# A change to a kernel

A Trainium2 kernel in Tile. Each change is traced through the code before it is run; then its result is given, and at the end why.

## The inputs

From the reference program:

~~~python
kernel_name = 'mk_gnn_ffn_d1_gnn_r8_42f988'
_drawn_inputs = setup_inputs
def setup_inputs(seed: int=0):
    np.random.seed(seed)
    _w = jnp.asarray
    def _rec_inputs():
        import jax
        import jax.numpy as jnp
        _gk = jax.random.key(seed)
        x = -0.0006008 + 1.001 * jax.random.normal(jax.random.fold_in(_gk, 1), (6250, 256), jnp.float32)
        src = jax.random.randint(jax.random.fold_in(_gk, 2), (100000,), 0, 6250, jnp.int32)
        dst = jax.random.randint(jax.random.fold_in(_gk, 3), (100000,), 0, 6250, jnp.int32)
        _o = jnp.argsort(dst, stable=True)
        src = src[_o]
        dst = dst[_o]
        return (x, src, dst)
    x, src, dst = _rec_inputs()
    def _L0_gnn_setup():
        import jax, jax.numpy as jnp
        import numpy as np
        N_NODES = 1250
        key = jax.random.key(seed)
        k1, k2, k3, k4 = jax.random.split(key, 4)
        h = jax.random.normal(k1, (N_NODES, 256), dtype=jnp.float32)
        edge_index = jax.random.randint(k2, (2, 40000), 0, N_NODES, dtype=jnp.int64)
        W = jax.random.normal(k3, (256, 512), dtype=jnp.float32) * (1.0 / np.sqrt(512.0))
        b = jax.random.normal(k4, (256,), dtype=jnp.float32) * 0.01
        return {'h': h, 'edge_index': edge_index, 'W': W, 'b': b}
    _L0_gnn_all = _L0_gnn_setup()
    _L0_gnn_in = {k: v for k, v in _L0_gnn_all.items() if k in ('W', 'b')}
    del _L0_gnn_all
    def _L0_ffn_setup():
        import jax, jax.numpy as jnp
        import numpy as np
        E = 8
        K = 2
        D = 256
        H = 512
        DOUT = 256
        EPS = 1e-05
        key = jax.random.key(seed)
        ks = jax.random.split(key, 9)
        s = 0.02
        return {'x': jax.random.normal(ks[0], (4, 1024, D), jnp.float32), 'gamma': 1.0 + 0.05 * jax.random.normal(ks[1], (D,), jnp.float32), 'beta': 0.05 * jax.random.normal(ks[2], (D,), jnp.float32), 'Wr': 0.01 * jax.random.normal(ks[3], (D, E), jnp.float32), 'br': jnp.zeros((E,), jnp.float32), 'W1': s * jax.random.normal(ks[4], (E, D, H), jnp.float32), 'b1': s * jax.random.normal(ks[5], (E, H), jnp.float32), 'W2': s * jax.random.normal(ks[6], (E, H, DOUT), jnp.float32), 'b2': s * jax.random.normal(ks[7], (E, DOUT), jnp.float32)}
    _L0_ffn_all = _L0_ffn_setup()
    _L0_ffn_in = {k: v for k, v in _L0_ffn_all.items() if k in ('gamma', 'beta', 'Wr', 'br', 'W1', 'b1', 'W2', 'b2')}
    del _L0_ffn_all
    return {'x': x, 'src': src, 'dst': dst, 'L0_gnn_W': _L0_gnn_in['W'], 'L0_gnn_b': _L0_gnn_in['b'], 'L0_ffn_gamma': _L0_ffn_in['gamma'], 'L0_ffn_beta': _L0_ffn_in['beta'], 'L0_ffn_Wr': _L0_ffn_in['Wr'], 'L0_ffn_br': _L0_ffn_in['br'], 'L0_ffn_W1': _L0_ffn_in['W1'], 'L0_ffn_b1': _L0_ffn_in['b1'], 'L0_ffn_W2': _L0_ffn_in['W2'], 'L0_ffn_b2': _L0_ffn_in['b2']}
def setup_inputs(seed=0):
    import zlib
    import numpy as np
    out = dict(_drawn_inputs(seed))
    spreads = {'L0_ffn_br': (0.0, 0.1)}
    factors = {'L0_gnn_b': 7.441,
     'L0_ffn_gamma': 7.443,
     'L0_ffn_beta': 6.444,
     'L0_ffn_b1': 8.0,
     'L0_ffn_b2': 5.237}
    for name, (base, spread) in spreads.items():
        noise = np.random.default_rng([zlib.crc32(name.encode()), seed]).standard_normal(out[name].shape)
        drawn = base * np.exp(spread * noise) if base else spread * noise
        out[name] = jnp.asarray(drawn.astype(out[name].dtype))
    for name, factor in factors.items():
        out[name] = (out[name] * factor).astype(out[name].dtype)
    return out
~~~

## The kernel

This version passes the check below. Parts that the changes do not touch are left out, as marked.

~~~python
from contextlib import ExitStack
import concourse.bass as bass
import concourse.tile as tile
from concourse import mybir
from concourse.masks import make_identity
# ... lines 6 to 11 stand in the diff
PSUM = bass.MemoryType.PSUM
DRAM = bass.MemoryType.DRAM
ET = mybir.EngineType
P = 128
EPS = 1e-5
C = 14
TB = 4
UB = 2
CW = 4
CAP = 64
# ... lines 22 to 28 stand in the diff
                   wr, br, w1, b1, w2, b2, out):
    nc = tc.nc
    N, D = x.shape
    NX, H = w1.shape[0], w1.shape[2]
    KD, KH = D // P, H // P
    NT = -(-N // P)
    TAIL = N - (NT - 1) * P
    EW = C * P
    W = src.shape[1]
    DZ = D + NX
    DA = DZ + 1
    HR = NT * P
# ... lines 41 to 48 left out
    for n, tiles in BATCHES:
        B = Group()
        B.first, B.n, B.tiles = sum(b.n for b in batches), n, tiles
        B.at = HS + XS * sum(b.tiles for b in batches)
        B.row = batches[-1].end_row if batches else 0
        B.more_row = B.row + n * NX * SH
        B.end_row = B.more_row + XS * tiles
        B.left = n * NX * SH // (2 * P) + tiles
        batches.append(B)
    const = ctx.enter_context(tc.tile_pool(name="const", bufs=1))
# ... lines 59 to 65 stand in the diff
    AR = -(-(N + EW) // P)
    x1_d = dram.tile([N + P, D], F32, name="x1_d")
    PR = CAP * D // 4
    plan_d = dram.tile([-(-(N + P) // PR) * PR, 4], F32, name="plan_d")
    acc_d = dram.tile([AR * P, DA], F32, name="acc_d")
    ident = const.tile([P, P], F32, name="ident")
    make_identity(nc, ident)
    ones = const.tile([P, P], F32, name="ones")
    nc.vector.memset(ones, 1.0)
    before = const.tile([P, NX, NX], F32, name="before")
    cols = ps.tile([P, 2 * P], F32, name="cols", bufs=1)
    lane = const.tile([P, 1], F32, name="lane")
    col = cols[:, :P]
    upper = const.tile([P, P], F32, name="upper")
    fast_pools = ctx.enter_context(ExitStack())
    edges = fast_pools.enter_context(tc.tile_pool(name="edges", bufs=1))
    rstd_x = edges.tile([P, NT], F32, name="rstd_x")
    u_pools = fast_pools.enter_context(ExitStack())
    u_pool = u_pools.enter_context(tc.tile_pool(name="u", bufs=2))
    x_t = u_pool.tile([P, NT, KD, P], F32, name="x_t", bufs=1)
    gc = u_pool.tile([P, 2 * KD, DZ + NX], F32, name="gc", bufs=1)
    early_pools = ctx.enter_context(ExitStack())
    early = early_pools.enter_context(tc.tile_pool(name="early", bufs=2, side="right"))
    br_sb = const.tile([P, NX], F32, name="br_sb")
    gamma_sb = const.tile([P, KD], F32, name="gamma_sb")
    beta_sb = const.tile([P, KD], F32, name="beta_sb")
    wr_sb = const.tile([P, KD, NX], F32, name="wr_sb")
    gw_sb = early.tile([P, 2 * KD, DZ], F32, name="gw_sb", bufs=1)
    gw_rows = early.tile([P, KD, 2 * D], F32, name="gw_rows", bufs=1)
    gb_p = early.tile([P, KD], F32, name="gb_p", bufs=1)
# ... lines 96 to 105 left out
    order = ctx.enter_context(ExitStack())
    order.enter_context(tc.manual_schedule(engines={ET.PE, ET.SP, ET.Pool, ET.DVE, ET.Activation}))
    ej = early.tile([P, NX, NX], I32, name="ej", bufs=1)
    nc.gpsimd.iota(ej, pattern=[[-1, NX], [1, NX]], base=0, channel_multiplier=0)
    coli = early.tile([P, 2 * P], I32, name="coli", bufs=1)
    nc.gpsimd.iota(coli, pattern=[[1, 2 * P]], base=0, channel_multiplier=0)
    lanei = early.tile([P, 1], I32, name="lanei", bufs=1)
# ... lines 113 to 123 stand in the diff
        nc.vector.tensor_scalar(upper, col, lane, None, op0=ALU.is_gt)
    def root(a, n, width):
        r = small.tile([P, width], F32, name="root")
        nc.scalar.activation(r[:, :n], a[:, :n], AF.Sqrt)
        return r
    def rsqrt(y, a, r, n, width):
        nc.vector.reciprocal(y[:, :n], r[:, :n])
# ... lines 131 to 133 left out
        nc.vector.tensor_scalar(t[:, :n], t[:, :n], -0.5, 1.5, op0=ALU.mult, op1=ALU.add)
        nc.vector.tensor_mul(y[:, :n], y[:, :n], t[:, :n])
    def statistics(mv, t):
        st = small.tile([P, 6], F32, name="st")
        nc.vector.bn_stats(st, t)
        nc.vector.bn_aggr(mv, st)
    def load_x(pool, name, t0, n, width, bufs):
        full = n - 1 if t0 + n == NT and TAIL < P else n
        xt = pool.tile([P, width, D], F32, name=name, bufs=bufs)
        if full < n:
            nc.vector.memset(xt[:, full, :], 0.0)
            nc.sync.dma_start(xt[:TAIL, full, :], x[(t0 + full) * P:N, :])
        step = 1 if t0 == 0 and width == TB else TB
        for i in range(0, full, step):
            m = min(step, full - i)
            nc.sync.dma_start(xt[:, i:i + m, :],
                              x[(t0 + i) * P:(t0 + i + m) * P, :].rearrange("(t p) d -> p t d", p=P))
        return xt
    def rows_of(d, t0, n):
        return d[t0 * P:(t0 + n) * P, :].rearrange("(t p) d -> p t d", p=P)
    rc = const.tile([P, KD, NX], F32, name="rc")
    router_b = const.tile([P, NX], F32, name="router_b")
    gb_r = const.tile([P, NX], F32, name="gb_r")
    def router_weights():
        wg = early.tile([P, KD, NX], F32, name="wg", bufs=1)
        for k in range(KD):
            nc.vector.tensor_scalar(wg[:, k, :], wr_sb[:, k, :], gamma_sb[:, k:k + 1], None, op0=ALU.mult)
        pr = ps.tile([P, NX], F32, name="py", bufs=1)
        for k in range(KD):
            nc.tensor.matmul(pr, ones, wg[:, k, :], start=(k == 0), stop=(k == KD - 1))
        for k in range(KD):
            nc.vector.scalar_tensor_tensor(rc[:, k, :], pr, -1.0 / D, wg[:, k, :], op0=ALU.mult, op1=ALU.add)
    def router_columns(h):
        pr = ps.tile([P, KD, NX], F32, name="py", bufs=1)
# ... lines 168 to 172 left out
    def router_biases():
        wide = early.tile([P, 2, KD, P], F32, name="wide_b", bufs=1)
        nc.vector.tensor_copy(wide[:, 0], gb_p[:, :, None].to_broadcast([P, KD, P]))
        nc.vector.tensor_copy(wide[:, 1], beta_sb[:, :, None].to_broadcast([P, KD, P]))
        return wide
    def add_biases(wide):
        pr = ps.tile([P, 2, NX], F32, name="py", bufs=1)
# ... lines 180 to 183 left out
        nc.vector.tensor_tensor(router_b, pr[:, 1, :], br_sb, op=ALU.add)
    def center_weights(h):
        pc = ps.tile([P, DZ], F32, name="pm")
        for k in range(KD):
            nc.tensor.matmul(pc, ones, gw_sb[:, h * KD + k, :], start=(k == 0), stop=(k == KD - 1))
        for k in range(KD):
            nc.vector.scalar_tensor_tensor(gc[:, h * KD + k, :DZ], pc, -1.0 / D, gw_sb[:, h * KD + k, :],
                                           op0=ALU.mult, op1=ALU.add)
            if h == 0:
                nc.vector.tensor_copy(gc[:, k, DZ:], rc[:, k, :])
    def product(t, h):
        n = DZ if h else DZ + NX
        pz = ps.tile([P, n], F32, name=("ph", "pm")[t % 2])
        for k in range(KD):
            nc.tensor.matmul(pz, x_t[:, t, k, :], gc[:, h * KD + k, :n], start=(k == 0), stop=(k == KD - 1))
        return pz
    def z_statistics(A, some):
        if A.mv is None:
            A.mv = small.tile([P, 2 * TB, 2], F32, name="mv", bufs=2)
        for i in some:
            t = A.first + i
            statistics(A.mv[:, i, :], xts[t - t % TB][:, t % TB, :])
    def z_deviations(A):
        a = small.tile([P, 2 * TB], F32, name="var_eps")
        nc.vector.tensor_scalar(a[:, :A.n], A.mv[:, :A.n, 1], EPS, None, op0=ALU.add)
# ... lines 209 to 240 stand in the diff
    def gather_raw():
# ... lines 242 to 248 stand in the diff
        nc.sync.dma_start(follow, dst_next)
        return follow
    def check_order(follow, i):
        some = slice(i * W // 2, (i + 1) * W // 2)
        down = u_pool.tile([P, W // 2, C], F32, name="down", bufs=1)
        nc.vector.tensor_tensor(down, dst_i[:, some], follow[:, some], op=ALU.is_gt)
        nc.vector.reduce_max(wrong[:, i:i + 1], down.rearrange("p g c -> p (g c)"), axis=AX.X)
    start_i = edges.tile([1, W], I32, name="start_i")
    span_i = edges.tile([1, W], I32, name="span_i")
    bases = edges.tile([P, 2, W + 1], F32, name="bases")
    token = edges.tile([P, W], F32, name="token")
    tail_i = edges.tile([P, 1], I32, name="tail_i")
    wrongs = const.tile([1, 1], F32, name="wrongs")
    def place_windows():
        rows = early.tile([1, 2, W + 1], F32, name="rows", bufs=1)
        nc.vector.tensor_copy(rows[:, 0, :W], dst_i[0:1, :, 0])
        nc.vector.memset(rows[:, 0, 0:1], 0.0)
        nc.vector.memset(rows[:, 0, W:], float(N))
        nc.vector.memset(rows[:, 1, W:], 0.0)
        nc.vector.tensor_tensor(rows[:, 1, :W], rows[:, 0, 1:], rows[:, 0, :W], op=ALU.subtract)
        furthest = early.tile([1, W], F32, name="furthest", bufs=1)
        nc.vector.tensor_scalar(furthest, cols[0:1, :W], float(P - 1), float(N - P), op0=ALU.mult, op1=ALU.min)
        nc.vector.memset(furthest[:, W - 1:], float(N))
        nc.vector.tensor_tensor(start_i, rows[:, 0, :W], furthest, op=ALU.min)
        nc.vector.tensor_scalar(span_i, rows[:, 1, :W], 0.0, float(P - 1), op0=ALU.max, op1=ALU.min)
        return rows
    def spread_windows(rows):
        pb = ps.tile([P, 2, W + 1], F32, name="py", bufs=1)
        nc.tensor.matmul(pb, ones[0:1, :], rows, start=True, stop=True)
        nc.vector.tensor_copy(bases, pb)
    def place_rows():
        nc.vector.tensor_scalar(token, bases[:, 1, :W], lane, None, op0=ALU.is_gt)
        tail_f = early.tile([P, 1], F32, name="tail_f", bufs=1)
        nc.vector.tensor_tensor(tail_f, bases[:, 0, W - 1:W], lane, op=ALU.add)
        nc.vector.tensor_scalar(tail_f, tail_f, float(N - 1), None, op0=ALU.min)
        nc.vector.tensor_copy(tail_i, tail_f)
    def check_windows():
        wide = early.tile([P, W], F32, name="wide", bufs=1)
        nc.vector.tensor_scalar(wide[:, :W - 1], bases[:, 1, :W - 1], float(P - 1), None, op0=ALU.is_gt)
        nc.vector.tensor_scalar(wide[:, W - 1:], bases[:, 1, W - 1:W], float(P), None, op0=ALU.is_gt)
        late = early.tile([P, W], F32, name="late", bufs=1)
        nc.vector.tensor_scalar(late, cols[:, :W], N / W, -float(LATE), op0=ALU.mult, op1=ALU.add)
        nc.vector.tensor_tensor(late, late, bases[:, 0, :W], op=ALU.is_gt)
        nc.vector.tensor_add(wide, wide, late)
        wide_any = early.tile([P, 1], F32, name="wide_any", bufs=1)
        nc.vector.reduce_sum(wide_any, wide, axis=AX.X)
        nc.vector.scalar_tensor_tensor(wrong[:, 2:3], bases[:, 0, W - 2:W - 1], float(N - P), wide_any,
                                       op0=ALU.is_gt, op1=ALU.add)
    def sum_wrongs():
        pw = ps.tile([1, 3], F32, name="py", bufs=1)
        nc.tensor.matmul(pw, ones[:, 0:1], wrong, start=True, stop=True)
        nc.vector.reduce_sum(wrongs, pw, axis=AX.X)
    def u_stages():
        def load(B):
            B.x = load_x(u_pool, "xu", B.first, B.n, UB, 4)
        def one(B):
            B.ut = u_pool.tile([P, UB, DZ], F32, name="u_t", bufs=3)
            nc.vector.tensor_tensor(B.ut[:, :B.n, :D], B.x[:, :B.n, :],
                                    gb_sb[:, None, :].to_broadcast([P, B.n, D]), op=ALU.add)
        def two(B):
            for i in range(B.n):
                t = B.first + i
                pu = product(t, 0)
                nc.vector.tensor_tensor(B.ut[:, i, D:], pu[:, DZ:], gb_r, op=ALU.add)
                nc.vector.scalar_tensor_tensor(B.ut[:, i, :], pu[:, :DZ], rstd_x[:, t:t + 1], B.ut[:, i, :],
                                               op0=ALU.mult, op1=ALU.add)
        def put(B):
            nc.sync.dma_start(rows_of(u_d, B.first, B.n), B.ut[:, :B.n, :])
        pairs = []
        for t0 in range(0, NT, UB):
            B = Group()
            B.first, B.n = t0, min(UB, NT - t0)
            pairs.append(B)
# ... lines 322 to 332 left out
    blocks = list(range(0, NT, TB))
    mvs, xts = {}, {}
    def load_block(t0):
        n = min(TB, NT - t0)
        xts[t0] = load_x(early, "xt", t0, n, TB, 6)
        nc.sync.dma_start(x_t[:, t0:t0 + n], x_cols[:, t0:t0 + n])
    for t0 in blocks[:4]:
        load_block(t0)
    load_edges()
    gb_sb = u_pool.tile([P, D], F32, name="gb_sb", bufs=1)
    nc.sync.dma_start(gb_sb, bass.AP(tensor=gb.tensor, offset=gb.offset, ap=[[0, P], [1, D]]))
    placed_rows = []
    def some(f, g, first, n):
        return lambda: f(range(g * C + first, g * C + min(first + n, C)))
    wide_b = []
    steps = [[constants], [lambda: placed_rows.append(place_windows())], [lambda: router_columns(0)],
             [lambda: spread_windows(placed_rows[0])], [lambda: wide_b.append(router_biases())],
# ... lines 350 to 355 left out
    ahead, t0 = [], 0
    while t0 < NT:
        A = Group()
        A.first, A.n, A.mv = t0, min(TB if t0 < 2 * TB else 2 * TB, NT - t0), None
        pieces = [lambda A=A, i=i: z_statistics(A, range(i, min(i + 2, A.n))) for i in range(0, A.n, 2)]
        last = pieces.pop()
        pieces.append(lambda A=A, last=last: (last(), z_deviations(A)))
        if t0 == 0:
            for f in pieces:
                f()
        else:
            ahead += pieces
        t0 += A.n
    for t0 in blocks:
        if t0 + 4 * TB in blocks:
            load_block(t0 + 4 * TB)
# ... lines 372 to 377 stand in the diff
    scale_raw(range(C))
    u_tasks = u_stages()
    follow = load_follow()
    zero = u_pool.tile([CAP, D], F32, name="zero", bufs=1)
    nc.vector.memset(zero, 0.0)
    early_pools.close()
    b1_sb = const.tile([P, NX, KH], F32, name="b1_sb")
    b2_sb = const.tile([P, NX, D], F32, name="b2_sb")
    def all_rows(row, dims):
        return bass.AP(tensor=row.tensor, offset=row.offset, ap=[[0, P], *dims])
# ... lines 388 to 400 left out
    def variances(G):
        n = G.n
        G.a = small.tile([P, CW], F32, name="var_eps4")
        nc.vector.tensor_scalar(G.a[:, :n], G.mv[:, :n, 1], 1.0 + EPS, EPS * EPS, op0=ALU.mult, op1=ALU.add)
    def norms(G, work):
        n = G.n
        y = G.scale = small.tile([P, CW], F32, name="rstd")
        rsqrt(y, G.a, G.root, n, CW)
        G.xn = []
        for i in range(n):
            xn = work.tile([P, D], F32, name="xn", bufs=min(n, CW))
            nc.vector.tensor_scalar(xn, G.x1[i][:, :D], G.mv[:, i, 0:1], y[:, i:i + 1],
                                    op0=ALU.subtract, op1=ALU.mult)
            G.xn.append(xn)
    def roots(G):
        G.root = root(G.a, G.n, CW)
    def logits(G):
        n = G.n
        lg = G.lg = small.tile([P, CW, NX], F32, name="lg", bufs=2)
        for i in range(n):
            nc.vector.scalar_tensor_tensor(lg[:, i, :], G.x1[i][:, D:], G.scale[:, i:i + 1], router_b,
                                           op0=ALU.mult, op1=ALU.add)
    def route(G, work):
# ... lines 424 to 427 left out
        nc.vector.tensor_tensor(less[:, :n], lg[:, :n], top[:, :n, None].to_broadcast([P, n, NX]),
                                op=ALU.subtract)
        G.less = less
        other = lg[:, :n, None, :].to_broadcast([P, n, NX, NX])
        own = lg[:, :n, :, None].to_broadcast([P, n, NX, NX])
        ahead = small.tile([P, CW, NX, NX], F32, name="ahead", bufs=1)
        nc.vector.tensor_tensor(ahead[:, :n], other, own, op=ALU.is_equal)
        nc.vector.tensor_tensor(ahead[:, :n], ahead[:, :n],
                                before[:, None, :, :].to_broadcast([P, n, NX, NX]), op=ALU.mult)
# ... lines 437 to 439 left out
        G.rank = work.tile([P, CW, NX], F32, name="rank", bufs=2)
# ... lines 441 to 444 left out
    def weigh(G, work):
        n = G.n
        nc.vector.scalar_tensor_tensor(G.ex[:, :n], G.rank[:, :n], 2.0, G.ex[:, :n],
                                       op0=ALU.is_lt, op1=ALU.mult)
        total = small.tile([P, CW], F32, name="wsum")
        nc.vector.reduce_sum(total[:, :n], G.ex[:, :n], axis=AX.X)
        nc.vector.reciprocal(total[:, :n], total[:, :n])
        G.w = work.tile([P, CW, NX], F32, name="w", bufs=GB)
        nc.vector.tensor_tensor(G.w[:, :n], G.ex[:, :n], total[:, :n, None].to_broadcast([P, n, NX]),
# ... lines 454 to 459 stand in the diff
        r = nc.values_load(start_i[0:1, g:g + 1], engines=(ET.SP,), min_val=0, max_val=N - P if g < W - 1 else N,
                           skip_runtime_bounds_check_because="clamped to it")
# ... lines 462 to 482 stand in the diff
    def turn_raw_sums(V):
        pt = ps.tile([P, KD, P], F32, name="pm")
        for k in range(KD):
            nc.tensor.transpose(pt[:, k, :], V.raw[:, k * P:(k + 1) * P], ident)
        V.raw_t = work.tile([P, KD, P], F32, name="raw_t", bufs=1)
        nc.scalar.activation(V.raw_t, pt, AF.Copy)
    def multiply_raw_sums(V):
        for k in range(KD):
# ... lines 491 to 500 stand in the diff
    def share_row(V):
        if V.g < W - 1:
            r = nc.values_load(span_i[0:1, V.g:V.g + 1], engines=(ET.SP,), min_val=0, max_val=P - 1,
                               skip_runtime_bounds_check_because="clamped to it")
            V.row = work.tile([1, DA], F32, name="row", bufs=1)
            nc.sync.dma_start(V.row, sums_d[V.g % 2][bass.ds(r, 1), :])
    def load_u(V):
        if V.g < W - 1:
            V.x1 = work.tile([P, DZ], F32, name="x1", bufs=CW)
            nc.sync.dma_start(V.x1, u_d[window_rows(V.g), :])
        else:
            V.x1 = u_last
    u_last = edges.tile([P, DZ], F32, name="u_last")
    def load_last():
        nc.gpsimd.indirect_dma_start(
            out=u_last, out_offset=None, in_=u_d[:, :],
# ... lines 517 to 523 stand in the diff
    def choices(G):
        n = G.n
        both = G.both = small.tile([P, 2, CW, NX], F32, name="both", bufs=2)
        nc.vector.scalar_tensor_tensor(both[:, 0], G.rank, 2.0,
                                       token[:, G.first:G.first + n, None].to_broadcast([P, n, NX]),
                                       op0=ALU.is_lt, op1=ALU.mult)
        less = small.tile([P, CW, NX, NX], F32, name="ahead", bufs=1)
        nc.vector.tensor_tensor(less, both[:, 0, :, None, :].to_broadcast([P, n, NX, NX]),
                                before[:, None, :, :].to_broadcast([P, n, NX, NX]), op=ALU.mult)
        nc.vector.reduce_sum(both[:, 1], less, axis=AX.X)
    def count_tokens(G, K):
        n, both = G.n, G.both
        pc = ps.tile([P, 3, CW, NX], F32, name="pm")
        nc.tensor.matmul(pc[:, 0:2], ones, both, start=True, stop=True)
        nc.tensor.matmul(pc[:, 2], upper, both[:, 0], start=True, stop=True)
        nc.vector.tensor_copy(K.count, pc[0:1, 0:2])
        place = work.tile([P, CW, NX], F32, name="place", bufs=GB)
        nc.vector.scalar_tensor_tensor(place, pc[:, 2], 1.0, both[:, 0], op0=ALU.add, op1=ALU.mult)
        G.place = place
        q = small.tile([P, CW, NX], F32, name="q", bufs=2)
        nc.vector.tensor_tensor(q, both[:, 0], pc[:, 1], op=ALU.mult)
# ... lines 545 to 550 left out
        nc.vector.tensor_scalar(q2, q2, -1.0, None, op0=ALU.add)
    def one_hot_slots(G, i):
        to = work.tile([P, 2 * P], F32, name="to", bufs=3)
        nc.vector.tensor_scalar(to, cols, G.to[:, 0, i:i + 1], None, op0=ALU.is_equal)
        nc.vector.scalar_tensor_tensor(to, cols, G.to[:, 1, i:i + 1], to, op0=ALU.is_equal, op1=ALU.add)
        G.one_hot[i] = to
    def sort_tokens(G, i):
        px = ps.tile([P, KD, 2 * P], F32, name="pm")
        for k in range(KD):
            nc.tensor.matmul(px[:, k, :], G.xn[i][:, k * P:(k + 1) * P], G.one_hot[i], start=True, stop=True)
        for k in range(KD):
            at = (i * KD + k) * 2 * P
            nc.scalar.activation(xs[:, at:at + 2 * P], px[:, k, :], AF.Identity,
                                 bias=beta_sb[:, k:k + 1], scale=gamma_sb[:, k:k + 1])
    for i, B in enumerate(batches):
        B.end = edges.tile([1, NX], F32, name=f"end{i}")
        B.limit = edges.tile([1, NX], F32, name=f"limit{i}")
        B.of = edges.tile([1, B.tiles], F32, name=f"of{i}")
        B.used = edges.tile([1, 1], F32, name=f"used{i}")
        for state in (B.end, B.limit, B.of, B.used):
            nc.vector.memset(state, 0.0)
    def share_runs(K):
# ... lines 573 to 575 left out
        nc.vector.tensor_tensor(part, K.count_e[:, :, None, :].to_broadcast([1, NX, CW, CW]),
                                before[0:1, None, :CW, :CW].to_broadcast([1, NX, CW, CW]), op=ALU.mult)
# ... lines 578 to 585 left out
    def place_rest(K):
        B = K.batch
        rest = K.rest = small.tile([1, NX], F32, name="rest", bufs=1)
        nc.vector.reduce_sum(rest, K.count_e, axis=AX.X)
        nc.vector.tensor_tensor(rest, rest, K.kept, op=ALU.subtract)
# ... lines 591 to 594 left out
        nc.vector.tensor_tensor(lower8, before[0:1], need[:, None, :].to_broadcast([1, NX, NX]), op=ALU.mult)
        tile_of = K.tile_of = small.tile([1, NX], F32, name="tile_of", bufs=1)
        nc.vector.reduce_sum(tile_of, lower8, axis=AX.X)
        nc.vector.tensor_scalar(tile_of, tile_of, B.used, None, op0=ALU.add)
# ... lines 599 to 602 left out
        for state, ahead, to in ((B.end, 0.0, K.rest_at), (B.limit, float(P), B.limit)):
            step = small.tile([1, NX], F32, name="step", bufs=1)
            nc.vector.scalar_tensor_tensor(step, at, ahead, state, op0=ALU.add, op1=ALU.subtract)
# ... lines 606 to 608 left out
    def place_runs(K):
        B, runs = K.batch, K.runs_f
        shift = small.tile([1, NX], F32, name="shift", bufs=1)
        nc.vector.scalar_tensor_tensor(shift, K.rest_at, float(B.at - K.at), K.kept, op0=ALU.add, op1=ALU.subtract)
        nc.vector.scalar_tensor_tensor(shift, cols[0:1, :NX], -float(SH), shift, op0=ALU.mult, op1=ALU.add)
        at = small.tile([1, NX, CW], F32, name="within", bufs=1)
        nc.vector.tensor_tensor(at, K.over, shift[:, :, None].to_broadcast([1, NX, CW]), op=ALU.mult)
        nc.vector.tensor_add(at, at, runs[:, :, :, 0])
        nc.vector.scalar_tensor_tensor(at, cols[0:1, :NX, None].to_broadcast([1, NX, CW]), float(SH), at,
                                       op0=ALU.mult, op1=ALU.add)
        K.row_f = work.tile([1, NX, CW], F32, name="row_f")
        nc.vector.scalar_tensor_tensor(K.row_f, K.over, float(B.more_row - K.row - (B.at - K.at)), at,
                                       op0=ALU.mult, op1=ALU.add)
        nc.vector.tensor_scalar(runs[:, :, :, 0], at, float(K.at), float(K.last), op0=ALU.add, op1=ALU.min)
# ... lines 623 to 625 left out
    def tile_experts(K):
# ... lines 627 to 636 left out
        high = small.tile([1, 3], F32, name="high", bufs=1)
# ... lines 638 to 646 left out
    def find_rows(K):
# ... lines 648 to 652 left out
        row = small.tile([P, CW, NX], F32, name="q", bufs=2)
        nc.vector.scalar_tensor_tensor(row, G.place, float(K.row - 1), pr.rearrange("p e j -> p j e"),
                                       op0=ALU.add, op1=ALU.add)
        nc.vector.scalar_tensor_tensor(row, G.place, 0.0, row, op0=ALU.is_gt, op1=ALU.mult)
# ... lines 657 to 679 left out
    def copy_runs(K, e):
        if e == 0:
            assert K.index < 2 or Ks[K.index - 2].left == 0
        lowest = min(K.at, K.batch.at)
# ... lines 684 to 686 left out
        for j in range(CW):
            to_at = nc.s_assert_within(v[2 * j], lowest, K.last,
# ... lines 689 to 694 left out
            nc.scalar.activation(xe[:, :, bass.ds(to_at, CAP)], src[:, :, bass.ds(src_at, CAP)], AF.Copy)
# ... lines 696 to 701 left out
    def expert_stages(K):
        B = K.batch
        def hidden(U, h):
            if h == 0:
                U.hid = slots.tile([P, KH, 2 * P], F32, name="hid")
            ph = ps.tile([P, KH // 2, 2 * P], F32, name="ph")
# ... lines 708 to 719 left out
        def result(U, h):
            if h == 0:
                U.py = ps.tile([P, 2, D], F32, name="py", bufs=1)
# ... lines 723 to 725 left out
            if h == 1:
                ys = slots.tile([P, 2, D], F32, name="rows", bufs=3)
                nc.vector.tensor_tensor(ys, U.py, b2_sb[:, U.e:U.e + 2, :], op=ALU.add)
                at = K.row + U.e * SH
                nc.sync.dma_start(y_d[at:at + 2 * P, :].rearrange("(t p) d -> p t d", p=P), ys)
                K.left -= 1
                B.left -= 1
        items = []
        for e in range(0, NX, 2):
            U = Group()
            U.e = e
            items.append([[(2.0, lambda U=U, h=h: hidden(U, h)) for h in range(2)],
                          [(1.75, lambda U=U, h=h: result(U, h)) for h in range(2)]])
        K.left = len(items)
        return in_turn(items, K)
    def more_stages(B):
        def one(T):
# ... lines 743 to 748 left out
            ph = ps.tile([P, H], F32, name="ph")
# ... lines 750 to 753 left out
            T.pre = slots.tile([P, H], F32, name="rows", bufs=3)
            nc.vector.tensor_copy(T.pre, ph)
        def two(T):
            pt = ps.tile([P, KH, P], F32, name="ph")
# ... lines 758 to 763 left out
        def three(T):
            py = ps.tile([P, 2, D], F32, name="py", bufs=1)
# ... lines 766 to 769 left out
            ys = slots.tile([P, 2, D], F32, name="rows", bufs=3)
            nc.vector.tensor_tensor(ys[:, 0, :], py[:, 0, :],
                                    b2_sb[:, bass.ds(T.e, 1), :].rearrange("p a d -> p (a d)"), op=ALU.add)
            at = B.more_row + T.first * XS
            nc.sync.dma_start(y_d[at:at + P, :], ys[:, 0, :])
            B.left -= 1
        items = []
        for i in range(B.tiles):
            T = Group()
            T.first = i
# ... lines 780 to 788 stand in the diff
        V.o = spare()[:count]
        nc.sync.dma_start(V.o, x1_d[V.rows, :])
        V.y2 = [spare()[:count] for _ in range(2)]
        for r in range(2):
            nc.gpsimd.indirect_dma_start(
                out=V.y2[r], out_offset=None, in_=y_d[:K.batch.end_row, :],
                in_offset=bass.IndirectOffsetOnAxis(ap=plans[:count, n, r:r + 1], axis=0))
    def add_rows(n, V):
        count = V.rows.stop - V.rows.start
        for r in range(2):
            nc.vector.scalar_tensor_tensor(V.o, V.y2[r], plans.bitcast(F32)[:count, n, 2 + r:3 + r], V.o,
                                           op0=ALU.mult, op1=ALU.add)
# ... lines 801 to 807 stand in the diff
        runs, rest, place, tiles, copied, rows, pace, start, apart = 30, 33, 36, 39, 40, 46, 1.5, 60, 2
    class LastSteps:
        x1, var, roots, norms, route, exps, weigh, choices, count = 2, 4, 5, 6, 7, 8, 9, 10, 12
        hot, sort = (13, 14, 17, 18), (15, 16, 19, 20)
        runs, rest, place, tiles, copied, rows, pace, start, apart = 15, 16, 19, 24, 21, 22, 1, 29, 1
    def at(t, f, *args):
        later.setdefault(max(t, now), []).append(lambda: f(*args))
    def window_done(V, G, K, t):
        i = V.g - K.first
        S = LastSteps if K.first + CW == W else Steps
        G.x1.append(V.x1)
        more = 0
        if V.g < RAW:
# ... lines 821 to 829 left out
        at(t + S.x1 + more, statistics, G.mv[:, i, :], V.x1[:, :D])
# ... lines 831 to 834 left out
        at(t + S.norms, norms, G, work)
        at(t + S.norms, logits, G)
        at(t + S.route, route, G, work)
        at(t + S.exps, exps, G)
        at(t + S.weigh, weigh, G, work)
# ... lines 840 to 842 left out
        for m in range(CW):
            at(t + S.hot[m], one_hot_slots, G, m)
# ... lines 845 to 851 left out
        at(t + S.rows, find_rows, K)
        for m in range(CW):
            at(t + S.rows + 1 + m * S.apart, put_plan, G, m)
        at(t + S.rows + 2 + CW * S.apart, load_plans, K)
        at(t + S.start, start_experts, K)
    def start_experts(K):
        B = K.batch
        tasks.extend(expert_stages(K))
        if K.index == B.first + B.n - 1:
            tasks.extend(more_stages(B))
        Ks.append(K)
        sums.extend((K, n) for n in K.nodes)
    def sum_rows():
        nonlocal due, added
        if now < W * C:
            added = clock + 3.0
        while adds and now >= W * C and (added <= clock or not (sums or tasks)):
# ... lines 869 to 882 stand in the diff
    def after(t):
        nonlocal now, spent, clock
        now = t
        while later.get(t):
            later[t].pop(0)()
        later.pop(t, None)
        clock += 0.6 if t < W * C else 0.3 if tasks else 1.2
        pace = 0.6 if W * C - 56 <= t < W * C else 0.72 if t < W * C else 1.2 if len(Ks) < W // CW else 2.0
        spent = min(spent + pace, pace) if tasks else 0.0
        while tasks and spent > 0:
            us, f, _ = tasks.pop(0)
            spent -= us
            clock += us
            f()
        sum_rows()
    def new_window(g, V_before):
        V = Group()
        V.g, V.before, V.hot = g, V_before, []
        hot_tiles(V, 0)
        return V
# ... lines 903 to 909 stand in the diff
    at(18, sum_wrongs)
    for index in range(W // CW):
        K = Group()
        K.index, K.first = index, index * CW
        K.batch = next(B for B in batches if index < B.first + B.n)
        K.row = K.batch.row + (index - K.batch.first) * NX * SH
        K.at = 0 if index % 2 == 0 else SC - HS
        K.last = max(K.at + HS, K.batch.at + XS * K.batch.tiles) - CAP
        K.count = work.tile([1, 2, CW, NX], F32, name="count")
# ... lines 919 to 921 left out
        for g in range(K.first, K.first + CW):
            if g > 0:
                V = V_next
            for c in range(C):
                t = g * C + c
                add_edges(V, c)
                if c == 0:
# ... lines 929 to 936 stand in the diff
                if u_tasks and t % 2 == 0:
                    u_tasks.pop(0)()
                    if not u_tasks:
                        u_pools.close()
                        slots = fast_pools.enter_context(tc.tile_pool(name="slots", bufs=2))
                        at(t + 60, load_last)
# ... lines 943 to 948 left out
                if c == HC + 5:
                    load_u(V)
                if c == C - 1:
                    window_done(V, G, K, t)
                after(t)
    t = W * C
    while later or tasks or sums or adds:
        after(t)
        t += 1
    order.close()
    wrong_i = const.tile([1, 1], I32, name="wrong_i")
    nc.vector.tensor_scalar(wrong_i, wrongs, 0.0, None, op0=ALU.is_gt)
    fast_pools.close()
    wrong_r = nc.values_load(wrong_i[0:1, 0:1], min_val=0, max_val=1,
                             skip_runtime_bounds_check_because="a comparison's result")
    with tc.If(wrong_r > 0), tc.tile_pool(name="gp", bufs=1) as gp:
        w1_sb, w2_sb, parts = weights(gp)
        for to, what in parts:
            nc.sync.dma_start(to, what)
        zeros = gp.tile([P, DA], F32, name="zeros")
        nc.vector.memset(zeros, 0.0)
        nc.sync.dma_start(acc_d.rearrange("(p a) d -> p a d", p=P),
                          zeros[:, None, :].to_broadcast([P, AR, DA]))
        lower = gp.tile([P, P], F32, name="lower")
        nc.vector.tensor_scalar(lower, col, lane, None, op0=ALU.is_lt)
        with tc.For_i(0, W * C) as j:
            idx = gp.tile([P, 2], I32, name="idx")
            for k, i in enumerate((src_i, dst_i)):
# ... lines 977 to 985 stand in the diff
            nc.tensor.transpose(pr, own.to_broadcast([P, P]), ident)
            same = gp.tile([P, P], F32, name="same")
            nc.vector.tensor_scalar(same, pr, own, None, op0=ALU.is_equal)
            earlier = gp.tile([P, P], F32, name="earlier")
            nc.vector.tensor_mul(earlier, same, lower)
            count = gp.tile([P, 1], F32, name="count")
            nc.vector.reduce_sum(count, earlier, axis=AX.X)
            spare = gp.tile([P, 1], F32, name="spare")
            nc.vector.scalar_tensor_tensor(spare, lane, float(N), own, op0=ALU.add, op1=ALU.subtract)
            nc.vector.scalar_tensor_tensor(spare, count, 0.0, spare, op0=ALU.is_gt, op1=ALU.mult)
            to = gp.tile([P, 1], I32, name="to")
            nc.vector.tensor_add(to, spare, own)
            pm = ps.tile([P, DA], F32, name="pS")
            nc.tensor.matmul(pm, same, ze, start=True, stop=True)
            merged = gp.tile([P, DA], F32, name="merged")
            nc.scalar.activation(merged, pm, AF.Copy)
            nc.gpsimd.indirect_dma_start(
                out=acc_d[:, :], out_offset=bass.IndirectOffsetOnAxis(ap=to, axis=0),
                in_=merged, in_offset=None, compute_op=ALU.add)
        def node_tile(rows):
            G = Group()
            G.n = 1
            sums = gp.tile([P, DA], F32, name="sums")
            uw = gp.tile([P, DZ], F32, name="uw")
            nc.sync.dma_start(sums, acc_d[rows, :])
            nc.sync.dma_start(uw, u_d[rows, :])
            rdeg = gp.tile([P, 1], F32, name="rdeg")
            nc.vector.tensor_scalar(rdeg, sums[:, DZ:], 1.0, None, op0=ALU.max)
            nc.vector.reciprocal(rdeg, rdeg)
            acc = gp.tile([P, DZ], F32, name="acc")
            nc.vector.scalar_tensor_tensor(acc, sums[:, :DZ], rdeg, uw, op0=ALU.mult, op1=ALU.add)
            G.x1 = [acc]
            G.mv = gp.tile([P, 1, 2], F32, name="mv1")
            statistics(G.mv[:, 0, :], acc[:, :D])
            variances(G)
            roots(G)
            norms(G, gp)
            logits(G)
            xn_t = gp.tile([P, KD, P], F32, name="xn_t")
            for k in range(KD):
                pt = ps.tile([P, P], F32, name="pm")
                nc.tensor.transpose(pt, G.xn[0][:, k * P:(k + 1) * P], ident)
                nc.scalar.activation(xn_t[:, k, :], pt, AF.Identity, bias=beta_sb[:, k:k + 1],
                                     scale=gamma_sb[:, k:k + 1])
            route(G, gp)
            exps(G)
            weigh(G, gp)
            for e in range(NX):
                hid = gp.tile([P, KH, P], F32, name="hid")
                for c in range(KH):
                    ph = ps.tile([P, P], F32, name="ph")
# ... lines 1037 to 1040 left out
                py = ps.tile([P, D], F32, name="py", bufs=1)
                for c in range(KH):
                    nc.tensor.matmul(py, hid[:, c, :], w2_sb[:, e, c, :], start=(c == 0), stop=(c == KH - 1))
                y = gp.tile([P, D], F32, name="y")
                nc.vector.tensor_tensor(y, py, b2_sb[:, e, :], op=ALU.add)
                nc.vector.scalar_tensor_tensor(acc[:, :D], y, G.w[:, 0, e:e + 1], acc[:, :D],
                                               op0=ALU.mult, op1=ALU.add)
            nc.sync.dma_start(out[rows, :], acc[:, :D])
# ... lines 1049 to 1051 left out
def kernel(**inputs):
# ... lines 1053 to 1055 left out
    def columns(x):
        rows = np.concatenate([x, np.zeros((-len(x) % P, x.shape[1]), x.dtype)])
        return rows.reshape(-1, P, x.shape[1] // P, P).transpose(3, 0, 2, 1)
    def lanes(edges):
        return edges.reshape(-1, C, P).transpose(2, 0, 1)
    a = {k: np.asarray(v) for k, v in inputs.items()}
    experts = a["L0_ffn_b1"].shape[0]
    rest = -len(a["dst"]) % (C * P)
# ... lines 1064 to 1093 left out
~~~

## The check

Each version is built for the chip and then run in the instruction-level simulator with its race detector on. The run must end, and the outputs must be finite and agree with the reference within bounds. A version can fail by a data race, a semaphore race, a deadlock, NaN or inf, wrong values, a read of memory that it has not written, or a refusal by the build. The simulator fills memory that was never written with NaN and refuses most reads of bytes that still belong to an earlier tile. Tile gives a tile its slot at its first write; tiles of one tag take their slots in the order in which the code first writes them, while other ready work may be reordered; a deadlock over slots is found when the kernel is built. The race detector takes semaphore waits and drains, with what follows from them, as order. Queue order serves between TensorE's matmuls and transposes, except in the row-tile case below; on another engine it does not order a compute instruction's write after an earlier compute instruction's read, whatever the distance. It also counts as data races, when nothing orders them, two engines on one PSUM bank and 32-partition quadrant, reads included; two matmuls from different row tiles of one tiling mode into one bank and quadrant; and two Pool instructions in which different Q7 cores both read or both write the same 16 partitions, the cores being counted from each operand's start partition. A wait on an engine's compute instruction covers its earlier compute instructions. Most reads of SBUF or PSUM bytes last written under another tensor's name are refused, padding included.

## Change 1, to the kernel above

~~~diff
--- before.py
+++ after.py
@@ -6,6 +6,7 @@
 from concourse._compat import with_exitstack
 F32 = mybir.dt.float32
 I32 = mybir.dt.int32
+F32R = mybir.dt.float32r
 AF = mybir.ActivationFunctionType
 ALU = mybir.AluOpType
 AX = mybir.AxisListType
@@ -22,7 +23,9 @@
 BATCHES = (8, 8), (5, 5), (1, 2)
 GB = 3
 LATE = 40
-XG = 28
+XG = 14
+XF = 9
+HIGH = -4096
 RAW = 1
 @with_exitstack
 def gnn_ffn_kernel(ctx: ExitStack, tc: tile.TileContext, x, x_cols, src, dst, dst_next, gw, gw_t, gb, gb_cols, gamma, beta,
@@ -59,7 +62,7 @@
     small = ctx.enter_context(tc.tile_pool(name="small", bufs=3))
     ps = ctx.enter_context(tc.tile_pool(name="ps", bufs=2, space=PSUM))
     dram = ctx.enter_context(tc.tile_pool(name="dram", bufs=1, space=DRAM))
-    z_d = dram.tile([HR, DZ], F32, name="z_d")
+    z_d = dram.tile([HR, 2 * DZ], F32, name="z_d")
     u_d = dram.tile([HR, DZ], F32, name="u_d")
     sums_d = [dram.tile([P, DA], F32, name=f"sums_d{i}") for i in range(2)]
     y_d = dram.tile([batches[-1].end_row, D], F32, name="y_d")
@@ -113,11 +116,13 @@
     nc.gpsimd.iota(lanei, pattern=[[1, 1]], base=0, channel_multiplier=1)
     src_i = const.tile([P, W, C], I32, name="src_i")
     dst_i = const.tile([P, W, C], I32, name="dst_i")
-    xg = [edges.tile([P, DA], F32, name=f"xg{i}") for i in range(XG)]
+    xr = [u_pool.tile([P, DA], F32, name=f"xr{i}", bufs=1) for i in range(RAW * C)]
+    high = const.tile([P, 1], I32, name="high")
     def constants():
-        for g in xg:
+        for g in xr:
             nc.vector.memset(g[:, D:DZ], 0.0)
             nc.vector.memset(g[:, DZ:], 1.0)
+        nc.vector.memset(high, HIGH)
         nc.vector.tensor_scalar(before, ej, 0.0, None, op0=ALU.is_lt)
         nc.scalar.activation(cols, coli, AF.Copy)
         nc.vector.tensor_copy(lane, lanei)
@@ -209,32 +214,43 @@
         rsqrt(rstd_x[:, A.first:A.first + A.n], a, root(a, A.n, 2 * TB), A.n, 2 * TB)
     def z_block(t0, between):
         n = min(TB, NT - t0)
-        zt = early.tile([P, TB, DZ], F32, name="zt", bufs=3)
+        zt = early.tile([P, TB, 2, DZ], F32, name="zt", bufs=3)
         for i in range(0, n, 2):
             m = min(2, n - i)
             for j in range(m):
                 t = t0 + i + j
-                nc.scalar.activation(zt[:, i + j, :], product(t, 1), AF.Identity, scale=rstd_x[:, t:t + 1])
-            if i + m == n or t0 >= blocks[-3]:
-                i0 = i if t0 >= blocks[-3] else 0
-                nc.sync.dma_start(rows_of(z_d, t0 + i0, i + m - i0), zt[:, i0:i + m, :])
+                nc.scalar.activation(zt[:, i + j, 1, :], product(t, 1), AF.Identity, scale=rstd_x[:, t:t + 1])
+            for f in splits:
+                f()
+            i0 = i if t0 >= blocks[-3] else 0
+            splits[:] = [lambda i=i, m=m, last=i + m == n or t0 >= blocks[-3]:
+                         split(zt, t0, i, m, i0 if last else None)]
             for _ in ahead[:2 if t0 == TB else 1]:
                 ahead.pop(0)()
             if between:
                 for f in between.pop(0):
                     f()
+    splits = []
+    def split(zt, t0, i, m, i0):
+        both = zt[:, i:i + m]
+        bits = both.bitcast(I32)
+        nc.vector.tensor_tensor(bits[:, :, 0, :], bits[:, :, 1, :], high[:, :, None].to_broadcast([P, m, DZ]),
+                                op=ALU.bitwise_and)
+        nc.vector.tensor_tensor(both[:, :, 1, :], both[:, :, 1, :], both[:, :, 0, :], op=ALU.subtract)
+        if i0 is not None:
+            nc.sync.dma_start(rows_of(z_d, t0 + i0, i + m - i0), zt[:, i0:i + m].rearrange("p t h d -> p t (h d)"))
     mv_e = edges.tile([P, RAW, C, 2], F32, name="mv_e")
     rstd_e = edges.tile([P, RAW, C], F32, name="rstd_e")
     def raw_statistics(some):
         for t in some:
-            statistics(mv_e[:, t // C, t % C, :], xg[t][:, :D])
+            statistics(mv_e[:, t // C, t % C, :], xr[t][:, :D])
     def raw_deviations(g):
         a = small.tile([P, C], F32, name="var_eps_e", bufs=1)
         nc.vector.tensor_scalar(a, mv_e[:, g, :, 1], EPS, None, op0=ALU.add)
         rsqrt(rstd_e[:, g, :], a, root(a, C, C), C, C)
     def scale_raw(some):
         for t in some:
-            nc.scalar.activation(xg[t][:, :D], xg[t][:, :D], AF.Identity, scale=rstd_e[:, t // C, t % C:t % C + 1])
+            nc.scalar.activation(xr[t][:, :D], xr[t][:, :D], AF.Identity, scale=rstd_e[:, t // C, t % C:t % C + 1])
     wrong = const.tile([P, 3], F32, name="wrong")
     def load_edges():
         nc.sync.dma_start(dst_i, dst)
@@ -242,7 +258,7 @@
         nc.sync.dma_start(src_i, src)
         for t in range(RAW * C):
             nc.gpsimd.indirect_dma_start(
-                out=xg[t][:, :D], out_offset=None, in_=x[:, :],
+                out=xr[t][:, :D], out_offset=None, in_=x[:, :],
                 in_offset=bass.IndirectOffsetOnAxis(ap=src_i[:, t // C, t % C:t % C + 1], axis=0))
     def load_follow():
         follow = u_pool.tile([P, W, C], I32, name="follow", bufs=1)
@@ -372,6 +388,8 @@
             if t0 + 4 * TB == blocks[-1]:
                 gather_raw()
         z_block(t0, steps if t0 >= blocks[3] else None)
+    for f in splits:
+        f()
     assert not ahead
     assert not steps
     raw_deviations(0)
@@ -454,6 +472,18 @@
                                 op=ALU.mult)
     work = fast_pools.enter_context(tc.tile_pool(name="work", bufs=2, side="right"))
     HC = C // 2
+    xg = [None] * XG
+    last_pool = fast_pools.enter_context(tc.tile_pool(name="last_rows", bufs=1, side="right"))
+    first_rows = fast_pools.enter_context(ExitStack())
+    pools = [first_rows.enter_context(tc.tile_pool(name="first_rows", bufs=1, side="right")), last_pool]
+    for i in range(XG):
+        xg[i] = pools[i >= XF].tile([P, 2 * DZ + 2], F32R, name=f"xg{i}")
+        nc.vector.memset(xg[i][:, 2 * DZ:].bitcast(F32), 1.0)
+    rows_free = []
+    def free_rows():
+        first_rows.close()
+        pool = fast_pools.enter_context(tc.tile_pool(name="spare", bufs=1, side="right"))
+        rows_free.extend(pool.tile([P, D], F32, name=f"spare{i}") for i in range(2 * XF))
     xs = work.tile([P, CW * KD * 2 * P + CAP], F32, name="xs", bufs=1)
     nc.vector.memset(xs[:, CW * KD * 2 * P:], 0.0)
     def window_rows(g):
@@ -462,21 +492,26 @@
         return bass.ds(r, P)
     def gather(g, c):
         nc.gpsimd.indirect_dma_start(
-            out=xg[(g * C + c) % XG][:, :DZ], out_offset=None, in_=z_d[:, :],
+            out=xg[(g * C + c) % XG][:, :2 * DZ], out_offset=None, in_=z_d[:, :],
             in_offset=bass.IndirectOffsetOnAxis(ap=src_i[:, g, c:c + 1], axis=0))
     def hot_tiles(V, c):
         if c == 0:
             V.rel = small.tile([P, C], F32, name="rel")
             nc.vector.tensor_scalar(V.rel, dst_i[:, V.g, :], bases[:, 0, V.g:V.g + 1], None, op0=ALU.subtract)
-        hot = work.tile([P, HC, P], F32, name="hot")
+        hot = work.tile([P, HC, P], F32R, name="hot")
         V.hot.append(hot)
         nc.vector.tensor_tensor(hot, col[:, None, :].to_broadcast([P, HC, P]),
                                 V.rel[:, c:c + HC, None].to_broadcast([P, HC, P]), op=ALU.is_equal)
     def add_edges(V, c):
         if c == 0:
-            V.pS = ps.tile([P, DA], F32, name="pS")
-        nc.tensor.matmul(V.pS, V.hot[c // HC][:, c % HC, :], xg[(V.g * C + c) % XG],
-                         start=(c == 0), stop=(c == C - 1))
+            V.pS = ps.tile([P, DA + 1], F32, name="pS")
+        hot, t = V.hot[c // HC][:, c % HC, :], V.g * C + c
+        if V.g < RAW:
+            nc.tensor.matmul(V.pS[:, :DA], hot.bitcast(F32), xr[t], start=(c == 0), stop=(c == C - 1))
+            return
+        rows = xg[t % XG]
+        nc.tensor.matmul(V.pS, hot, rows[:, DZ:], start=(c == 0), stop=False)
+        nc.tensor.matmul(V.pS[:, :DZ], hot, rows[:, :DZ], start=False, stop=(c == C - 1))
     def take_raw_sums(V):
         V.raw = work.tile([P, D], F32, name="raw", bufs=1)
         nc.scalar.activation(V.raw, V.pS[:, :D], AF.Copy)
@@ -491,10 +526,10 @@
             nc.tensor.matmul(V.pS[:, :DZ], V.raw_t[:, k, :], gc[:, KD + k, :DZ], start=(k == 0), stop=(k == KD - 1))
     def shared_row(V):
         if V.g > 0:
-            nc.vector.tensor_tensor(V.pS[0:1, :], V.pS[0:1, :], V.before.row, op=ALU.add)
+            nc.vector.tensor_tensor(V.pS[0:1, :DA], V.pS[0:1, :DA], V.before.row, op=ALU.add)
     def keep_sums(V):
         V.sums = work.tile([P, DA], F32, name="sums", bufs=1)
-        nc.scalar.activation(V.sums, V.pS, AF.Copy)
+        nc.scalar.activation(V.sums, V.pS[:, :DA], AF.Copy)
     def put_sums(V):
         if V.g < W - 1:
             nc.sync.dma_start(sums_d[V.g % 2], V.sums)
@@ -517,7 +552,7 @@
             in_offset=bass.IndirectOffsetOnAxis(ap=tail_i, axis=0))
     def window_x1(V):
         rdeg = small.tile([P, 1], F32, name="rdeg")
-        nc.vector.tensor_scalar(rdeg, V.pS[:, DZ:], 1.0, None, op0=ALU.max)
+        nc.vector.tensor_scalar(rdeg, V.pS[:, DZ:DA], 1.0, None, op0=ALU.max)
         nc.vector.reciprocal(rdeg, rdeg)
         nc.vector.scalar_tensor_tensor(V.x1, V.pS[:, :DZ], rdeg, V.x1, op0=ALU.mult, op1=ALU.add)
         nc.sync.dma_start(x1_d[window_rows(V.g), :], V.x1[:, :D])
@@ -780,9 +815,8 @@
             items.append([[(1.7, lambda T=T: one(T))], [(0.5, lambda T=T: two(T))], [(1.75, lambda T=T: three(T))]])
         return in_turn(items, B)
     def spare():
-        nonlocal spares
-        spares += 1
-        return xg[(W * C + spares - 1) % XG][:, :D]
+        rows_free.append(rows_free.pop(0))
+        return rows_free[-1]
     def gather_rows(K, n, V):
         V.rows = slice(n * P, min((n + 1) * P, N))
         count = V.rows.stop - V.rows.start
@@ -801,7 +835,7 @@
         nc.sync.dma_start(out[V.rows, :], V.o)
     tasks, later, Ks, sums, adds = [], {}, [], [], []
     slots, w1_sb, w2_sb, xe = None, None, None, None
-    now, spent, clock, due, added, spares = None, 0.0, 0.0, 0.0, 0.0, 0
+    now, spent, clock, due, added = None, 0.0, 0.0, 0.0, 0.0
     class Steps:
         x1, var, roots, norms, route, exps, weigh, choices, count = 2, 5, 7, 9, 11, 14, 15, 16, 19
         hot, sort = (22, 24, 26, 28), (26, 28, 30, 32)
@@ -869,14 +903,14 @@
             adds.pop(0)()
             added += 2.5
         left = W * C - 1 - now
-        while sums and not sums[0][0].batch.left and clock >= due and left < XG:
-            if 0 < left < XG and spares + 3 > XG - left:
+        while sums and not sums[0][0].batch.left and clock >= due and rows_free:
+            if left > 0 and 3 * len(adds) + 3 > len(rows_free):
                 return
             K, n = sums.pop(0)
             V = Group()
             gather_rows(K, n, V)
             adds.append(lambda n=n, V=V: add_rows(n, V))
-            while len(adds) > XG // 3 - 1:
+            while len(adds) > len(rows_free) // 3 - 1:
                 adds.pop(0)()
                 added += 2.5
             due = max(due, clock - 6.0) + (4.0 if left > 0 else 2.4)
@@ -903,7 +937,7 @@
     now = 0
     V = new_window(0, None)
     edge_tiles = [(g, c) for g in range(W) for c in range(C)]
-    for g, c in edge_tiles[RAW * C:XG]:
+    for g, c in edge_tiles[RAW * C:RAW * C + XG]:
         gather(g, c)
     at(6, check_order, follow, 0)
     at(12, check_order, follow, 1)
@@ -929,8 +963,10 @@
                     hot_tiles(V, HC)
                 if c == HC and g + 1 < W:
                     V_next = new_window(g + 1, V)
-                if t + XG < len(edge_tiles):
+                if RAW * C <= t < len(edge_tiles) - XG:
                     gather(*edge_tiles[t + XG])
+                if t == W * C - 1 - XG + XF:
+                    free_rows()
                 for to, what in loads[:1]:
                     loads.pop(0)
                     nc.sync.dma_start(to, what)
@@ -977,9 +1013,11 @@
                 nc.vector.tensor_copy(idx[:, k:k + 1], i.rearrange("p a b -> p (a b)")[:, bass.ds(j, 1)])
             ze = gp.tile([P, DA], F32, name="ze")
             nc.vector.memset(ze[:, DZ:], 1.0)
+            zh = gp.tile([P, 2 * DZ], F32, name="zh")
             nc.gpsimd.indirect_dma_start(
-                out=ze[:, :DZ], out_offset=None, in_=z_d[:, :],
+                out=zh, out_offset=None, in_=z_d[:, :],
                 in_offset=bass.IndirectOffsetOnAxis(ap=idx[:, 0:1], axis=0))
+            nc.vector.tensor_tensor(ze[:, :DZ], zh[:, :DZ], zh[:, DZ:], op=ALU.add)
             own = gp.tile([P, 1], F32, name="own")
             nc.vector.tensor_copy(own, idx[:, 1:2])
             pr = ps.tile([P, P], F32, name="pm")
~~~

### Trace

1. Hunks in order.
- `F32R` alias; `XG` 28→14, `XF = 9`, `HIGH = -4096`.
- `z_d` widens to `[HR, 2*DZ]`, high and low halves.
- Raw rows move to `xr` (14 tiles, `u_pool`); new `high` tile with a memset.
- `zt` becomes `[P, TB, 2, DZ]`; deferred `split` does AND, subtract and the store to `z_d`.
- Raw statistics, scale and gather use `xr`; a last flush of `splits`.
- New F32R `xg` tiles `[P, 2*DZ+2]` in `first_rows` (0..8) and `last_rows` (9..13); `free_rows`, 18 `spare` tiles.
- `gather` writes `:2*DZ`; `hot` is F32R; `pS` is `DA+1` wide, two matmuls per edge tile.
- `pS` readers sliced to `:DA`; `spare()` rotates `rows_free`; `sum_rows` limits; gather schedule; slow path adds the halves.

2. Numbers. N=6250, D=256, NX=8, DZ=264, DA=265, NT=49, TAIL=106. BATCHES give 14 groups, so W=56 and W*C=784; 56×1792=100352 covers 100000 edges. `blocks` = 0,4,…,48; `blocks[-3]`=40.

3. Does every `z_d` row get stored? The lambda binds `i`, `m`, `last` by default but takes `zt`, `t0`, `i0` from the closure, and `i0` is reassigned only after `for f in splits: f()`.
- Block 0: i=0 queues last=False; i=2 runs it with no store, then queues last=True, i0=0. That runs in block 4 with block 0's closure and stores rows 0..3.
- Block 40: i=0 queues i0=0, last=True; it runs at i=2 before `i0` becomes 2, storing tiles 40,41. The i=2 split stores 42,43.
- Block 48: n=1, run by the final flush. All 49 tiles are stored, half 0 by the AND and half 1 by activation and subtract.
At most two `zt` are open against `bufs=3`.

4. Is the split exact and legal? -4096 is 0xFFFFF000: sign, exponent and 11 mantissa bits stay. The Trainium skill, "DVE: scalar operands, raw-bit mode, write accounting and state across instructions", states that AND is exact on the 32-bit lane in raw-bit mode. All three operands are I32 and start at partition 0. `z - hi` is exact in fp32, so hi+lo=z. `high` is set in `constants`, `steps[0]`, run from `t0 >= blocks[3]`=12 on.

5. Step 4 raises an ordering question: when does `memset(high, HIGH)` come against the first read of `high`? `z_block(t0, steps if t0 >= blocks[3] else None)` passes `None` for t0 = 0, 4, 8. So `constants` first runs in block 12, after its i=0 pair. The first `split` runs in block 0 at i=2 and reads `high[:, :, None].to_broadcast(...)`. Counting the splits written before `constants`: (0,i=0) at block 0 i=2, (0,i=2) at block 4 i=0, (4,0), (4,2), (8,0), and (8,2) at block 12 i=0, where `for f in splits` stands above `between.pop(0)`. Six ANDs read `high` before any write.

6. Could something else write `high` earlier? The tile is new; apart from its read in `split`, the diff shows only the `const.tile` and the memset inside `constants`. The later `high = small.tile([1, 3], ...)` is local to `tile_experts`. Could `constants` be called earlier? Its one printed use is `steps = [[constants], ...`. Lines 350–355, left out, hold the end of the `steps` list; lines 372–377 are printed apart from the line that guards `load_block`'s follow-up, and hold no call. Reordering does not help: dependencies are tracked from the order of tracing, the read is traced first, so the memset is ordered after those reads, and DVE is in `manual_schedule`. The old users of `constants` (`before`, `cols`, `lane`, `upper`, count columns) are all read from `steps[1]` on, which is why late placement was harmless before. The AND in block 0 reads a tile with no write behind it, on every schedule.

7. What follows from that read? The tile has had no first write, so it is a read of unwritten memory. If the read ran on a NaN fill, the mask would be a NaN bit pattern; ANDing with it only clears bits of z, `hi` stays finite, and `lo = z - hi` may restore the sum. With a mask such as 0x7FC00000 the sign is lost: for negative z, hi is positive, lo = z − hi is rounded once, and hi+lo is z within an fp32 rounding. The values alone would then hardly show the fault; the failure rests on the read being flagged. The builder may also stop at a read of a tile without a slot; the Trainium skill does not say.

8. Gather schedule. Prefetch covers tiles 14..27, slots 0..13. In the loop t=14..769 gathers t+14 into slot t%14 after `add_edges` read it; last is tile 783. Window 0 uses `xr` only, read before `u_pools.close()` as long as `u_tasks` (25 pairs, one task per two t) outlast t=13. Final readers: tile 770 slot 0, 778 slot 8. `free_rows` fires at t=783−14+9=778, after `add_edges` for 778, and no gather follows 769. Tiles 779..783 sit in `last_pool`. `first_rows` was opened last on the right side, so it closes in order. 18×1024=18432 B fits in 9×530×4=19080 B.

9. Matmul columns. `rows[:, DZ:]` is 266 wide: lo, then two ones columns, into `pS` of 266 fp32 = 1064 B, one bank. Column 264 counts, 265 is spare. `start` only on the first matmul of c=0; the hi matmul finds its bits set and adds. Column 264 gains one count per edge. Readers stop at `:DA`, so the raw window's unwritten column 265 is not read.

10. F32R legality. The Trainium skill, "DMA: Bandwidth & Descriptors", says a float32r destination always casts and that casting needs the GpSimd queue; `gather` is on `nc.gpsimd`. The ones columns are written through `.bitcast(F32)` and consumed as F32R, and raw windows read `hot.bitcast(F32)`; whether the build refuses such mixing, the Trainium skill does not say. This stays a possible refusal.

11. Spare rotation. With 18 tiles, `len(adds) > 5` drains, so at most 6 groups of 3 are outstanding right after a gather: exactly 18. Each spare is written by DMA over `[:count]` before `add_rows` reads the same range.

12. Space. While `u_pool` is open: `xr` 14×1060=14840 B plus `xg` 14×2120=29680 B against the former 29680 B, a growth near 14.8 KB; `zt` grows 12672 B in `early` while `edges` shrinks by 29680 B. Left-out tiles prevent a total, so an overflow is possible but not shown.

13. Weighing. The certain fault is the read of `high` in `split` for blocks 0, 4 and 8 before `constants` writes it. A build refusal over space, F32R or that same read would come earlier but is only possible. A pass needs the unwritten read to go unflagged, with hi+lo still restoring z. The forecast is a read of memory never written.

Verdict before the run: it reads memory that it has not written, or goes out of bounds (chance of passing: 14 in 100).

### Result

The version read memory that it had not written, or went out of bounds.

~~~text
RuntimeError: Attempt to read data for sbuf tensor high_137 (id: 40) accessed memory that's uninitialized
~~~

## Trying a fix

Steps 5 and 6 of the trace found this: `high_137` in the message is the `high` tile, and the first uninitialized read is the AND in block 0. The memset must be traced before `z_block(0, ...)`, so it belongs beside the tile's allocation rather than in `constants`.

~~~diff
--- before.py
+++ after.py
@@ -119,9 +119,9 @@
     xr = [u_pool.tile([P, DA], F32, name=f"xr{i}", bufs=1) for i in range(RAW * C)]
     high = const.tile([P, 1], I32, name="high")
+    nc.vector.memset(high, HIGH)
     def constants():
         for g in xr:
             nc.vector.memset(g[:, D:DZ], 0.0)
             nc.vector.memset(g[:, DZ:], 1.0)
-        nc.vector.memset(high, HIGH)
         nc.vector.tensor_scalar(before, ej, 0.0, None, op0=ALU.is_lt)
         nc.scalar.activation(cols, coli, AF.Copy)
~~~

The one memset now precedes all splits on VectorE and writes the whole `[P, 1]` tile, so every AND reads an initialized mask. No bytes are added. The old run reached simulation, so its build and space held; moving one instruction should not upset them. A later fault in the F32R matmuls, the rotating spares or the pool closures may have been hidden, but the printed schedules agree. A pass is likely. Chance of passing: 80 in 100.

The patched version passed the check.

The pass confirms that the unwritten mask was the only fault the check met. The patched version was not run on a chip. The patch cures the fault and gives up no part of the change. "must be traced before `z_block(0, ...)`" is too strict: before the first `split`, at i=2 of that block, is enough.

## Why change 1 failed

The rule comes from the check: a VectorE read of bytes never written fails, whatever values follow. The passing kernel ran `constants` just as late, but had no mask tile, and its `z_block` read nothing that `constants` writes.

On a chip the mask would be stale bytes (not run). An AND only clears bits, so the high half stays finite and the two halves still sum to about z.

The trace in hindsight. Step 5 decided it; its count of six ANDs before `constants` recounts correctly. Step 6 is false in one detail: "printed apart from the line that guards `load_block`'s follow-up"; all six lines of that stretch are printed in the diff. The "rows 0..3" of step 3 are node tiles 0 to 3. Step 6 rested on left-out lines for the end of `steps`, step 8 on them for the length of `u_tasks`, and step 7 guessed the fill pattern (not run). The result settles step 7: the build accepted the read and the simulator flagged it. No second fault was named, and none showed; the patched version keeps the float32r mixing of step 10 and the tiles of step 12, so the build refuses neither.

To carry over. When a change adds a constant tile and puts its memset in a deferred set-up function such as `constants`, find the loop trip and the line at which that function is first called, and check that both the trip and, within one trip, the line come before the tile's first reader.
